# A change to a kernel

A Trainium2 kernel in Tile for eight cores. Each change is traced through the code before it is run; then its result is given, and at the end why.

## The inputs

From the reference program:

~~~python
kernel_name = 'mk_seq_postln_d2_jaxref_r8_e1a34d'
~~~

The reference program's inputs, by name, type and shape, before any split over the cores:

~~~text
L0_attn_x: bfloat16 [2, 512, 256]
L0_attn_Wq: bfloat16 [256, 256]
L0_attn_Wk: bfloat16 [256, 256]
L0_attn_Wv: bfloat16 [256, 256]
L0_attn_Wo: bfloat16 [256, 256]
L0_ffn_SU_ug: bfloat16 [256]
L0_ffn_SU_dp: bfloat16 [1024]
L0_ffn_Wscale_ug: bfloat16 [2048]
L0_ffn_Wscale_dp: bfloat16 [256]
L0_ffn_W_up: bfloat16 [1024, 256]
L0_ffn_W_gate: bfloat16 [1024, 256]
L0_ffn_W_down: bfloat16 [256, 1024]
L1_attn_w_qkv: bfloat16 [3072, 256]
L1_attn_w_out: bfloat16 [256, 2048]
L1_attn_q_norm_w: bfloat16 [64]
L1_attn_k_norm_w: bfloat16 [64]
L1_ffn_w_gate: bfloat16 [1024, 256]
L1_ffn_w_up: bfloat16 [1024, 256]
L1_ffn_w_down: bfloat16 [256, 1024]
~~~

## The kernel

This version passes the check below.

~~~python
import numpy as np
import ml_dtypes
from concourse import mybir
import concourse.bass as bass
BF = mybir.dt.bfloat16
F32 = mybir.dt.float32
I32 = mybir.dt.int32
A = mybir.AluOpType
AF = mybir.ActivationFunctionType
X = mybir.AxisListType.X
def input_shard_spec():
    return {"L0_attn_x": ("core_a", None, None)}
def _hadamard(n):
    h = np.ones((1, 1))
    while h.shape[0] < n:
        h = np.block([[h, h], [h, -h]])
    return h
def _tables():
    p = np.arange(128)
    cols = {}
    cols["ident"] = np.eye(128)
    cols["par"] = None
    cols["cmask"] = None
    cols["sel"] = np.stack([p < 64, p >= 64], 1) * 1.0
    cols["one"] = np.ones((128, 1))
    cols["pad"] = np.zeros((128, 1))
    cols["END1"] = np.zeros((128, 0))
    h = _hadamard(128)
    cols["h1024"] = np.concatenate([h / 32, -h / 32], 1)
    cols["h256"] = np.concatenate([h / 16, -h / 16], 1)
    m0 = []
    for c in range(4):
        q = np.arange(32)
        tok = 4 * q + c
        m0.append((p[:, None] <= tok[None, :]).astype(np.float64))
    cols["cmask"] = np.concatenate(m0, 1)
    i = (4 * np.arange(16)[None, :] + np.arange(4)[:, None]).reshape(-1)
    kp = np.concatenate([i, i + 64])[:, None]
    std = np.where((i[None, :] < kp) & (kp <= i[None, :] + 64), 0.0, -1e30)
    first = np.where(kp <= i[None, :], 0.0, -1e30)
    std2 = np.concatenate([std, std], 1)
    first2 = np.concatenate([first, first], 1)
    cols["wmask0"] = np.concatenate([first2, std2, std2, std2], 1)
    cols["wmask1"] = np.concatenate([std2] * 4, 1)
    par = ((p // 16) % 2)[:, None]
    cols["par"] = np.concatenate([(1 - par) * 0.25, par * 0.25], 1)
    inv = 1.0 / 10000.0 ** (np.arange(0, 64, 2) / 64.0)
    pos = (64 * np.arange(8)[:, None] + i[None, :]).reshape(-1)
    ang = pos[:, None] * inv[None, :]
    cos = np.concatenate([np.cos(ang), np.cos(ang)], 1).reshape(4, 128, 64).transpose(1, 0, 2)
    sin = np.concatenate([np.sin(ang), -np.sin(ang)], 1).reshape(4, 128, 64).transpose(1, 0, 2)
    cols["cos"] = cos.reshape(128, 256)
    cols["sin"] = sin.reshape(128, 256)
    off, at = {}, 0
    for k, v in cols.items():
        off[k] = (at, v.shape[1])
        at += v.shape[1]
    return np.concatenate(list(cols.values()), 1).astype(ml_dtypes.bfloat16), off
def kernel(tc, ins, outs):
    nc = tc.nc
    with (
        nc.allow_low_precision(reason="bf16 activations"),
        tc.sbuf_pool(name="w", bufs=1) as W,
        tc.sbuf_pool(name="r", bufs=3) as R,
        tc.psum_pool(name="pb", bufs=2) as PB,
        tc.psum_pool(name="pm", bufs=3) as PM,
        tc.psum_pool(name="pw", bufs=1) as PW,
        tc.manual_schedule(engines={mybir.EngineType.PE, mybir.EngineType.SP, mybir.EngineType.Pool}),
    ):
        _body(tc, nc, ins, outs[0], W, R, PB, PM, PW)
def _body(tc, nc, ins, out, W, R, PB, PM, PW):
    V, S, G, PE, SP = nc.vector, nc.scalar, nc.gpsimd, nc.tensor, nc.sync
    groups = [list(range(8))]
    def pm(dt=F32, n=512, name="pm"):
        return PM.tile([128, n], dt, name=name, tag="pm")
    def pb(name="pb"):
        return PB.tile([128, 2, 512], F32, name=name, tag="pb")
    wsrc_t = W.tile([128, 512], BF, name="wsrc_t")
    V.memset(wsrc_t[:], 0.0)
    wps = PW.tile([128, 512], F32, name="wps")
    def warm(n, cols=512):
        for _ in range(n):
            PE.matmul(wps[:, 0:cols], lhsT=wsrc_t[:, 0:128], rhs=wsrc_t[:, 0:cols], start=True, stop=True)
    x = ins["L0_attn_x"]
    xT = W.tile([128, 2, 512], BF, name="xT")
    SP.dma_start_transpose(out=xT[:], in_=x[0, :, :])
    def wload(key, rows, cols):
        t = W.tile([128, cols // 128, rows], BF, name="T_" + key)
        SP.dma_start_transpose(out=t[:], in_=ins[key][:, :])
        return t
    tab, off = _tables()
    dtab = nc.inline_tensor(tab)
    n1 = off["END1"][0]
    ct1 = W.tile([128, n1], BF, name="ct1")
    S.dma_start(out=ct1[:], in_=dtab[:, 0:n1])
    rows = W.tile([26, 128], BF, name="rows")
    S.dma_start(out=rows[0:2, :], in_=ins["L0_ffn_SU_ug"].rearrange("(k p) -> k p", p=128))
    S.dma_start(out=rows[2:10, :], in_=ins["L0_ffn_SU_dp"].rearrange("(k p) -> k p", p=128))
    S.dma_start(out=rows[10:26, :], in_=ins["L0_ffn_Wscale_ug"].rearrange("(k p) -> k p", p=128))
    wk = wload("L0_attn_Wk", 256, 256)
    wq = wload("L0_attn_Wq", 256, 256)
    wv = wload("L0_attn_Wv", 256, 256)
    wd0 = wload("L0_ffn_W_down", 256, 1024)
    ct2 = W.tile([128, tab.shape[1] - n1], BF, name="ct2")
    SP.dma_start(out=ct2[:], in_=dtab[:, n1:])
    wo = wload("L0_attn_Wo", 256, 256)
    wg0 = wload("L0_ffn_W_gate", 1024, 256)
    wu0 = wload("L0_ffn_W_up", 1024, 256)
    pid_sp = SP.partition_id()
    wqkv = W.tile([128, 2, 384], BF, name="wqkv")
    wsrc = ins["L1_attn_w_qkv"]
    SP.dma_start_transpose(out=wqkv[:, :, 0:256], in_=wsrc[bass.ds(pid_sp * 256, 256), :])
    SP.dma_start_transpose(out=wqkv[:, :, 256:320], in_=wsrc[bass.ds(pid_sp * 64 + 2048, 64), :])
    SP.dma_start_transpose(out=wqkv[:, :, 320:384], in_=wsrc[bass.ds(pid_sp * 64 + 2560, 64), :])
    wout = wload("L1_attn_w_out", 256, 2048)
    def C(k):
        a, n = off[k]
        if a < n1:
            return ct1[:, a : a + n]
        return ct2[:, a - n1 : a - n1 + n]
    ident = C("ident")
    def row(key, n, name):
        t = W.tile([128, n], BF, name=name)
        G.dma_start(out=t[:], in_=ins[key][:].partition_broadcast(128))
        return t
    ws_d = row("L0_ffn_Wscale_dp", 256, "ws_d")
    qnw = row("L1_attn_q_norm_w", 64, "qnw")
    knw = row("L1_attn_k_norm_w", 64, "knw")
    tenth = W.tile([128, 1], F32, name="tenth")
    V.memset(tenth[:], 0.1)
    neghalf = W.tile([128, 1], F32, name="neghalf")
    V.memset(neghalf[:], -0.5)
    v1 = W.tile([128, 4, 16, 17], BF, name="v1")
    G.memset(v1[:, :, :, 16:17], 1.0)
    wt = W.tile([128, 4, 16, 128], BF, name="wt")
    for j in range(1, 4):
        G.memset(wt[:, j, :, 0 : 32 * j], 0.0)
    va = [W.tile([128, 7, 65], BF, name="va%d" % b) for b in range(2)]
    for b in range(2):
        G.memset(va[b][:, :, 64:65], 1.0)
    pid_v = V.partition_id()
    cpos = V.snap(pid_v % 4)
    warm(9)
    xq = W.tile([128, 2, 128], BF, name="xq")
    V.tensor_copy(xq[:], xT[:].rearrange("p k (q c) -> p k q c", c=4)[:, :, :, bass.ds(cpos, 1)].rearrange("p k q c -> p k (q c)"))
    cmask = W.tile([128, 32], BF, name="cmask")
    V.tensor_copy(cmask[:], ct1[:, bass.ds(cpos * 32 + off["cmask"][0], 32)])
    par = W.tile([128, 2], F32, name="par")
    V.tensor_copy(par[:], C("par"))
    kT = W.tile([128, 2, 512], BF, name="kT")
    for oc in range(2):
        ps = pm()
        for k in range(2):
            PE.matmul(ps[:], lhsT=wk[:, k, 128 * oc : 128 * oc + 128], rhs=xT[:, k, :], start=k == 0, stop=k == 1)
        (S.copy if oc else V.tensor_copy)(kT[:, oc, :], ps[:])
    qbd = W.tile([128, 2, 2, 128], BF, name="qbd")
    ps = pm()
    for oc in range(2):
        for k in range(2):
            PE.matmul(ps[:, 128 * oc : 128 * oc + 128], lhsT=wq[:, k, 128 * oc : 128 * oc + 128], rhs=xq[:, k, :], start=k == 0, stop=k == 1)
    V.tensor_scalar(qbd[:, :, 0, :], ps[:, 0:256].rearrange("p (a q) -> p a q", a=2), par[:, 0:1], None, A.mult)
    S.mul(qbd[:, :, 1, :], ps[:, 0:256].rearrange("p (a q) -> p a q", a=2), par[:, 1:2])
    def vproj(half):
        ps = pm()
        for t in range(2):
            T = 2 * half + t
            for k in range(2):
                PE.matmul(ps[:, 256 * t : 256 * t + 256], lhsT=xT[:, k, 128 * T : 128 * T + 128], rhs=wv[:, k, :], start=k == 0, stop=k == 1)
        (S.copy if half else V.tensor_copy)(
            v1[:, 2 * half : 2 * half + 2, :, 0:16].rearrange("p t h d -> p (t h) d"), ps[:].rearrange("p (h d) -> p h d", d=16)
        )
    def scores(j):
        n = 128 - 32 * j
        for rp in range(2):
            ps = pb()
            for oc in range(2):
                for rr in range(2):
                    r = 2 * rp + rr
                    PE.matmul(
                        ps[:, rr, 2 * oc * n : 2 * oc * n + 2 * n],
                        lhsT=kT[32 * r : 32 * r + 32, oc, 128 * j : 128 * j + 128],
                        rhs=qbd[32 * r : 32 * r + 32, oc, :, 32 * j : 128],
                        start=True, stop=True,
                    )
            dst = wt[:, j, 8 * rp : 8 * rp + 8, 32 * j : 128].rearrange("p (r a) q -> p r a q", r=2)
            src = ps[:, :, 0 : 4 * n].rearrange("p r (a q) -> p r a q", a=4)
            if rp:
                V.tensor_scalar(dst, src, 0.1, 0.0, A.add, A.max)
            else:
                S.activation(dst, src, AF.Relu, bias=tenth[:, 0:1])
            dg = wt[:, j, 8 * rp : 8 * rp + 8, 32 * j : 32 * j + 32]
            (V if rp or j == 3 else G).tensor_tensor(dg, dg, cmask[:, None, :].to_broadcast((128, 8, 32)), A.mult)
    wdp = W.tile([128, 8, 256], BF, name="wdp")
    h1024 = C("h1024")
    def prep(pair):
        ps = pm()
        for t in range(2):
            o = 2 * pair + t
            for k in range(8):
                neg = 128 if bin(o & k).count("1") % 2 else 0
                PE.matmul(ps[:, 256 * t : 256 * t + 256], lhsT=h1024[:, neg : neg + 128], rhs=wd0[:, k, :], start=k == 0, stop=k == 7)
        for t in range(2):
            o = 2 * pair + t
            S.mul(wdp[:, o, :], ps[:, 256 * t : 256 * t + 256], s_all[:, o : o + 1])
            G.tensor_tensor(wdp[:, o, :], wdp[:, o, :], ws_d[:], A.mult)
    scores(0)
    vproj(0)
    vproj(1)
    scores(1)
    rps = pm(BF, 32, "rps")
    PE.transpose(rps[:, 0:26], rows[:], ident[0:26, 0:26])
    cols = W.tile([128, 26], F32, name="cols")
    S.copy(cols[:], rps[:, 0:26])
    su_ug, su_dp, ws_u, ws_g = cols[:, 0:2], cols[:, 2:10], cols[:, 10:18], cols[:, 18:26]
    half_g = W.tile([128, 8], F32, name="half_g")
    G.tensor_scalar(half_g[:], ws_g, 0.5, None, A.mult)
    s_all = W.tile([128, 8], F32, name="s_all")
    G.tensor_tensor(s_all[:], half_g[:], ws_u, A.mult)
    G.tensor_tensor(s_all[:], s_all[:], su_dp, A.mult)
    prep(0)
    scores(2)
    prep(1)
    scores(3)
    prep(2)
    av = pm()
    first = True
    for j in range(4):
        for h in range(16):
            oc, r, e = h // 8, (h // 2) % 4, h % 2
            PE.matmul(
                av[:, 17 * h : 17 * h + 17], lhsT=wt[:, j, 4 * r + 2 * oc + e, :], rhs=v1[:, j, h, :],
                start=first, stop=j == 3, skip_group_check=True,
            )
            first = False
    avv = av[:, 0:272].rearrange("p (h d) -> p h d", d=17)
    den = W.tile([128, 16], F32, name="den")
    V.tensor_scalar(den[:], avv[:, :, 16], 1e-6, None, A.add)
    V.reciprocal(den[:], den[:])
    at = W.tile([128, 16, 16], BF, name="at")
    V.tensor_tensor(at[:], avv[:, :, 0:16], den[:, :, None].to_broadcast((128, 16, 16)), A.mult)
    def transpose256(src, name):
        tp = pm(BF, 256, "tp")
        for k in range(2):
            PE.transpose(tp[:, 128 * k : 128 * k + 128], src[:, 128 * k : 128 * k + 128], ident)
        return tp
    def layernorm(y, name):
        st = R.tile([128, 6], F32, name="st")
        V.bn_stats(st[:], y)
        ag = R.tile([128, 2], F32, name="ag")
        V.bn_aggr(ag[:], st[:])
        ve = R.tile([128, 1], F32, name="ve")
        G.tensor_scalar(ve[:], ag[:, 1:2], 1e-5, None, A.add)
        rstd = R.tile([128, 1], F32, name="rstd")
        G.tensor_tensor(rstd[:], ve[:], neghalf[:], A.pow)
        xn = W.tile([128, 256], BF, name=name)
        V.tensor_scalar(xn[:], y, ag[:, 0:1], rstd[:, 0:1], A.subtract, A.mult)
        return xn
    prep(3)
    tp = transpose256(at[:].rearrange("p h d -> p (h d)"), "atT")
    atT = W.tile([128, 2, 128], BF, name="atT")
    V.tensor_copy(atT[:].rearrange("p k q -> p (k q)"), tp[:])
    y = pm()
    PE.matmul(y[:, 0:128], lhsT=xq[:, 0, :], rhs=ident, start=True, stop=False, skip_group_check=True)
    PE.matmul(y[:, 128:256], lhsT=xq[:, 1, :], rhs=ident, start=False, stop=False, skip_group_check=True)
    for k in range(2):
        PE.matmul(y[:, 0:256], lhsT=atT[:, k, :], rhs=wo[:, k, :], start=False, stop=k == 1, skip_group_check=True)
    warm(7)
    x1 = layernorm(y[:, 0:256], "x1")
    rc = W.tile([128, 4, 5, 64], BF, name="rc")
    rs = W.tile([128, 4, 5, 64], BF, name="rs")
    def rope_tables():
        for dst, k in ((rc, "cos"), (rs, "sin")):
            src = C(k).rearrange("p (t d) -> p t d", d=64)
            for h in range(5):
                w = qnw if h < 4 else knw
                G.tensor_tensor(dst[:, :, h, :], src, w[:, None, :].to_broadcast((128, 4, 64)), A.mult)
    tp = transpose256(x1[:], "x1T")
    x1s = W.tile([128, 2, 128], BF, name="x1s")
    V.tensor_scalar(x1s[:, 0, :], tp[:, 0:128], su_ug[:, 0:1], None, A.mult)
    S.mul(x1s[:, 1, :], tp[:, 128:256], su_ug[:, 1:2])
    h256 = C("h256")
    ps = pm()
    for o in range(2):
        for k in range(2):
            neg = 128 if (o and k) else 0
            PE.matmul(ps[:, 128 * o : 128 * o + 128], lhsT=h256[:, neg : neg + 128], rhs=x1s[:, k, :], start=k == 0, stop=k == 1)
    zT = W.tile([128, 2, 128], BF, name="zT")
    V.tensor_copy(zT[:, 0, :], ps[:, 0:128])
    S.copy(zT[:, 1, :], ps[:, 128:256])
    rope_tables()
    def ffn(wg, wu, wd, rhs, res, scaled, name):
        h = W.tile([128, 8, 128], BF, name=name)
        y = pm()[:, 0:256]
        PE.matmul(y[:], lhsT=ident, rhs=res[:], start=True, stop=False)
        for half in range(2):
            gu = pb()
            g, u = gu[:, 0, :], gu[:, 1, :]
            for w, ps in ((wg, g), (wu, u)):
                for i in range(4):
                    o = 128 * (4 * half + i)
                    for k in range(2):
                        PE.matmul(ps[:, 128 * i : 128 * i + 128], lhsT=w[:, k, o : o + 128], rhs=rhs[:, k, :], start=k == 0, stop=k == 1)
            t = R.tile([128, 512], F32, name="tanh")
            if scaled:
                for i in range(4):
                    S.activation(t[:, 128 * i : 128 * i + 128], g[:, 128 * i : 128 * i + 128], AF.Tanh, scale=half_g[:, 4 * half + i : 4 * half + i + 1])
            else:
                S.activation(t[:], g, AF.Tanh, scale=0.5)
            a = R.tile([128, 512], F32, name="silu")
            V.scalar_tensor_tensor(a[:], t[:], 1.0, g, A.add, A.mult)
            hh = h[:, 4 * half : 4 * half + 4, :].rearrange("p a q -> p (a q)")
            if scaled:
                V.tensor_tensor(hh, u, a[:], A.mult)
            else:
                V.scalar_tensor_tensor(hh, u, 0.5, a[:], A.mult, A.mult)
        warm(2)
        for k in range(4):
            PE.matmul(y[:], lhsT=h[:, k, :], rhs=wd[:, k, :], start=False, stop=False)
        warm(2)
        for k in range(4, 8):
            PE.matmul(y[:], lhsT=h[:, k, :], rhs=wd[:, k, :], start=False, stop=k == 7)
        warm(7)
        return y[:]
    x2 = layernorm(ffn(wg0, wu0, wdp, zT, x1, True, "h0"), "x2")
    tp = transpose256(x2[:], "x2T")
    x2T = W.tile([128, 2, 128], BF, name="x2T")
    V.tensor_copy(x2T[:].rearrange("p k q -> p (k q)"), tp[:])
    warm(10)
    x2a = W.tile([128, 8, 2, 128], BF, name="x2a")
    with tc.collective(replica_groups=groups, shared_outs=[x2a[:]], sems=1) as cc:
        cc.remote_dma_broadcast_einops(x2a[:], x2T[:], remote_sem=cc.sems[0], repeat="R p k f -> S p R k f")
        cc.wait_inc(cc.sems[0], 16, acquire=[x2a[:]])
    wg1 = wload("L1_ffn_w_gate", 1024, 256)
    wu1 = wload("L1_ffn_w_up", 1024, 256)
    wd1 = wload("L1_ffn_w_down", 256, 1024)
    xv = x2a[:].rearrange("p r k (m i) -> p r k m i", i=16)
    xc = W.tile([128, 2, 2, 512], BF, name="xc")
    for b in range(2):
        for k in range(2):
            eng = S.copy if (b, k) == (0, 1) else (G.tensor_copy if (b, k) == (1, 1) else V.tensor_copy)
            eng(xc[:, k, b, :].rearrange("p (m c i) -> p c m i", c=4, i=16), xv[:, 4 * b : 4 * b + 4, k, :, :])
    snd = W.tile([128, 8, 2, 8, 16], BF, name="snd")
    rrs, qks, tiles, sqs = [], [], {}, {}
    def p1(b):
        sq = W.tile([128, 3, 512], BF, name="sq%d" % b)
        ps = pb()
        pk = pm()
        for ch in range(3):
            dst, mm = (ps[:, ch, :], 128) if ch < 2 else (pk[0:64, :], 64)
            for k in range(2):
                PE.matmul(dst, lhsT=wqkv[:, k, 128 * ch : 128 * ch + mm], rhs=xc[:, k, b, :], start=k == 0, stop=k == 1)
        S.activation(sq[:, 0:2, :], ps[:], AF.Square)
        S.activation(sq[0:64, 2, :], pk[0:64, :], AF.Square)
        sqs[b] = sq
    def p2(b):
        sq = sqs[b]
        ps = pm()
        for T in range(4):
            t = slice(128 * T, 128 * T + 128)
            for ch in range(2):
                PE.matmul(ps[:, 5 * T + 2 * ch : 5 * T + 2 * ch + 2], lhsT=sq[:, ch, t], rhs=C("sel"), start=True, stop=True)
            PE.matmul(ps[:, 5 * T + 4 : 5 * T + 5], lhsT=sq[0:64, 2, t], rhs=C("one")[0:64, :], start=True, stop=True)
        ve = W.tile([128, 20], F32, name="ve%d" % b)
        V.tensor_scalar(ve[:], ps[:, 0:20], 1.0 / 64, 1e-6, A.mult, A.add)
        rr = W.tile([128, 20], F32, name="rr%d" % b)
        V.tensor_scalar(rr[:].bitcast(I32), ve[:].bitcast(I32), -0.5, 1597463007.0, A.mult, A.add)
        for _ in range(3):
            t1 = R.tile([128, 20], F32, name="nt")
            V.tensor_tensor(t1[:], rr[:], rr[:], A.mult)
            V.scalar_tensor_tensor(t1[:], t1[:], -0.5, ve[:], A.mult, A.mult)
            V.scalar_tensor_tensor(rr[:], t1[:], 1.5, rr[:], A.add, A.mult)
        rrs.append(rr)
        qks.append(W.tile([128, 3, 512], BF, name="qk%d" % b))
    def p3(n):
        b, T = divmod(n, 4)
        ps = pm()
        for k in range(2):
            PE.matmul(ps[:, 0:384], lhsT=xc[:, k, b, 128 * T : 128 * T + 128], rhs=wqkv[:, k, :], start=k == 0, stop=k == 1)
        qn = R.tile([128, 5, 64], BF, name="qn")
        V.tensor_tensor(qn[:], ps[:, 0:320].rearrange("p (h d) -> p h d", d=64), rrs[b][:, 5 * T : 5 * T + 5, None].to_broadcast((128, 5, 64)), A.mult)
        S.copy(va[b][:, T, 0:64], ps[:, 320:384])
        ta = R.tile([128, 5, 64], BF, name="ta")
        V.tensor_tensor(ta[:], qn[:], rc[:, T, :, :], A.mult)
        tb = R.tile([128, 5, 64], BF, name="tb")
        for hf in range(2):
            V.tensor_tensor(tb[:, :, 32 - 32 * hf : 64 - 32 * hf], qn[:, :, 32 * hf : 32 * hf + 32], rs[:, T, :, 32 * hf : 32 * hf + 32], A.mult)
        G.tensor_tensor(ta[:], ta[:], tb[:], A.add)
        tiles[n] = ta
    def vshift(b):
        ps = pm()
        for T in range(3):
            for k in range(2):
                PE.matmul(ps[:, 64 * T : 64 * T + 64], lhsT=xc[:, k, b, 128 * T + 64 : 128 * T + 192], rhs=wqkv[:, k, 320:384], start=k == 0, stop=k == 1)
        S.copy(va[b][:, 4:7, 0:64], ps[:, 0:192].rearrange("p (t d) -> p t d", d=64))
    def p4(n):
        b, T = divmod(n, 4)
        t = tiles.pop(n)
        ps = pm(BF, 384, "tqk")
        for h in range(2):
            PE.transpose(ps[:, 128 * h : 128 * h + 128], t[:, 2 * h : 2 * h + 2, :].rearrange("p h d -> p (h d)"), ident)
        for h in range(2):
            PE.transpose(ps[64 * h : 64 * h + 64, 256:384], t[:, 4, :], ident)
        S.copy(qks[b][:, :, 128 * T : 128 * T + 128], ps[:].rearrange("p (a q) -> p a q", a=3))
    pts, ons = {}, {}
    def sc(n):
        b, quad = divmod(n, 2)
        qk = qks[b]
        ps = pb()
        msk = C("wmask%d" % quad)
        for hp in range(2):
            PE.matmul(ps[:, hp, :], lhsT=ident, rhs=msk, start=True, stop=False, skip_group_check=True)
        for mm in range(4):
            for hp in range(2):
                m = 4 * quad + mm
                k0 = max(64 * (m - 1), 0)
                PE.matmul(
                    ps[:, hp, 128 * mm : 128 * mm + 128],
                    lhsT=qk[64 * hp : 64 * hp + 64, 2, k0 : k0 + 128],
                    rhs=qk[64 * hp : 64 * hp + 64, 0:2, 64 * m : 64 * m + 64],
                    start=False, stop=True, skip_group_check=True,
                )
        pt = R.tile([128, 2, 512], BF, name="pt")
        S.activation(pt[:], ps[:], AF.Exp, scale=0.125)
        pts[n] = pt
    def pv(n):
        b, quad = divmod(n, 2)
        pt = pts.pop(n)
        o = pb()
        for hp in range(2):
            for mm in range(4):
                m = 4 * quad + mm
                win = 0 if m == 0 else ((m - 1) // 2 if m % 2 else 4 + (m - 2) // 2)
                PE.matmul(o[:, hp, 65 * mm : 65 * mm + 65], lhsT=pt[:, hp, 128 * mm : 128 * mm + 128], rhs=va[b][:, win, :], start=True, stop=True)
        ov = o[:, :, 0:260].rearrange("p a (m d) -> p a m d", d=65)
        rd = R.tile([128, 2, 4], F32, name="rd")
        V.reciprocal(rd[:], ov[:, :, :, 64])
        on = R.tile([128, 4, 2, 64], BF, name="on")
        for hp in range(2):
            V.tensor_tensor(on[:, :, hp, :], ov[:, hp, :, 0:64], rd[:, hp, :, None].to_broadcast((128, 4, 64)), A.mult)
        ons[n] = on
    def tr(n):
        b, quad = divmod(n, 2)
        on = ons.pop(n)
        tp = pm(BF, 512, "otp")
        for mm in range(4):
            PE.transpose(tp[:, 128 * mm : 128 * mm + 128], on[:, mm, :, :].rearrange("p a d -> p (a d)"), ident)
        tv = tp[:].rearrange("p (m h c i) -> p h m c i", m=4, h=2, c=4)
        for h in range(2):
            S.copy(snd[:, 4 * b : 4 * b + 4, h, 4 * quad : 4 * quad + 4, :].rearrange("p c m i -> p m c i"), tv[:, h])
    p1(0)
    p1(1)
    p2(0)
    p2(1)
    p3(0)
    p3(1)
    p3(2)
    p4(0)
    p3(3)
    p4(1)
    p3(4)
    p4(2)
    p3(5)
    vshift(0)
    p4(3)
    p3(6)
    sc(0)
    p4(4)
    p3(7)
    sc(1)
    p4(5)
    vshift(1)
    pv(0)
    p4(6)
    tr(0)
    pv(1)
    p4(7)
    sc(2)
    tr(1)
    sc(3)
    pv(2)
    tr(2)
    pv(3)
    tr(3)
    warm(8)
    rcv = W.tile([128, 8, 2, 128], BF, name="rcv")
    with tc.collective(replica_groups=groups, shared_outs=[rcv[:]], sems=1) as cc:
        cc.remote_dma_broadcast_einops(
            rcv[:].rearrange("p r h q -> p r (h q)"), snd[:].rearrange("p s h m i -> p s (h m i)"),
            remote_sem=cc.sems[0], rearrange="R P S F -> S P R F",
        )
        cc.wait_inc(cc.sems[0], 16, acquire=[rcv[:]])
    y = pm()
    PE.matmul(y[:, 0:256], lhsT=ident, rhs=x2[:], start=True, stop=False)
    for r in range(8):
        for h in range(2):
            PE.matmul(y[:, 0:256], lhsT=rcv[:, r, h, :], rhs=wout[:, 2 * r + h, :], start=False, stop=(r == 7 and h == 1))
    warm(7)
    x3 = layernorm(y[:, 0:256], "x3")
    tp = transpose256(x3[:], "x3T")
    x3T = W.tile([128, 2, 128], BF, name="x3T")
    V.tensor_copy(x3T[:].rearrange("p k q -> p (k q)"), tp[:])
    x4 = layernorm(ffn(wg1, wu1, wd1, x3T, x3, False, "h1"), "x4")
    fin = W.tile([128, 8, 256], BF, name="fin")
    with tc.collective(replica_groups=groups, shared_outs=[fin[:]], sems=1) as cc:
        cc.remote_dma_broadcast_einops(fin[:], x4[:], remote_sem=cc.sems[0], repeat="R p f -> S p R f")
        cc.wait_inc(cc.sems[0], 16, acquire=[fin[:]])
    for b in range(2):
        (S if b else SP).dma_start(
            out=out[b].rearrange("(p c) d -> p (c d)", c=4),
            in_=fin[:, 4 * b : 4 * b + 4, :].rearrange("p c d -> p (c d)"),
        )
~~~

## The check

Each version is built for the chip and then run in the instruction-level simulator with its race detector on. The run must end, and the outputs must be finite and agree with the reference within bounds. A version can fail by a data race, a semaphore race, a deadlock, NaN or inf, wrong values, a read of memory that it has not written, or a refusal by the build. The simulator fills memory that was never written with NaN and refuses most reads of bytes that still belong to an earlier tile. Tile gives a tile its slot at its first write; tiles of one tag take their slots in the order in which the code first writes them, while other ready work may be reordered; a deadlock over slots is found when the kernel is built. The race detector takes semaphore waits and drains, with what follows from them, as order. Queue order serves between TensorE's matmuls and transposes, except in the row-tile case below; on another engine it does not order a compute instruction's write after an earlier compute instruction's read, whatever the distance. It also counts as data races, when nothing orders them, two engines on one PSUM bank and 32-partition quadrant, reads included; two matmuls from different row tiles of one tiling mode into one bank and quadrant; and two Pool instructions in which different Q7 cores both read or both write the same 16 partitions, the cores being counted from each operand's start partition. A wait on an engine's compute instruction covers its earlier compute instructions. Most reads of SBUF or PSUM bytes last written under another tensor's name are refused, padding included.

## Change 1, to the kernel above

~~~diff
--- before.py
+++ after.py
@@ -34,28 +34,22 @@
         tok = 4 * q + c
         m0.append((p[:, None] <= tok[None, :]).astype(np.float64))
     cols["cmask"] = np.concatenate(m0, 1)
-    i = (4 * np.arange(16)[None, :] + np.arange(4)[:, None]).reshape(-1)
-    kp = np.concatenate([i, i + 64])[:, None]
-    std = np.where((i[None, :] < kp) & (kp <= i[None, :] + 64), 0.0, -1e30)
-    first = np.where(kp <= i[None, :], 0.0, -1e30)
-    std2 = np.concatenate([std, std], 1)
-    first2 = np.concatenate([first, first], 1)
-    cols["wmask0"] = np.concatenate([first2, std2, std2, std2], 1)
-    cols["wmask1"] = np.concatenate([std2] * 4, 1)
+    kp, i = np.arange(128)[:, None], np.arange(64)[None, :]
+    std = np.where((i < kp) & (kp <= i + 64), 0.0, -1e30)
+    first = np.where((64 <= kp) & (kp <= i + 64), 0.0, -1e30)
+    cols["wmask"] = np.concatenate([first, std, std, std, std], 1)
     par = ((p // 16) % 2)[:, None]
     cols["par"] = np.concatenate([(1 - par) * 0.25, par * 0.25], 1)
-    inv = 1.0 / 10000.0 ** (np.arange(0, 64, 2) / 64.0)
-    pos = (64 * np.arange(8)[:, None] + i[None, :]).reshape(-1)
-    ang = pos[:, None] * inv[None, :]
-    cos = np.concatenate([np.cos(ang), np.cos(ang)], 1).reshape(4, 128, 64).transpose(1, 0, 2)
-    sin = np.concatenate([np.sin(ang), -np.sin(ang)], 1).reshape(4, 128, 64).transpose(1, 0, 2)
-    cols["cos"] = cos.reshape(128, 256)
-    cols["sin"] = sin.reshape(128, 256)
     off, at = {}, 0
     for k, v in cols.items():
         off[k] = (at, v.shape[1])
         at += v.shape[1]
     return np.concatenate(list(cols.values()), 1).astype(ml_dtypes.bfloat16), off
+def _rope_rows():
+    inv = 1.0 / 10000.0 ** (np.arange(0, 64, 2) / 64.0)
+    ang = np.arange(-64, 512)[:, None] * inv[None, :]
+    t = np.concatenate([np.cos(ang), np.cos(ang), np.sin(ang), -np.sin(ang)], 1)
+    return t.astype(ml_dtypes.bfloat16)
 def kernel(tc, ins, outs):
     nc = tc.nc
     with (
@@ -77,10 +71,10 @@
         return PB.tile([128, 2, 512], F32, name=name, tag="pb")
     wsrc_t = W.tile([128, 512], BF, name="wsrc_t")
     V.memset(wsrc_t[:], 0.0)
-    wps = PW.tile([128, 512], F32, name="wps")
+    spare = [PW.tile([128, 512], F32, name="wps", tag="wps")]
     def warm(n, cols=512):
         for _ in range(n):
-            PE.matmul(wps[:, 0:cols], lhsT=wsrc_t[:, 0:128], rhs=wsrc_t[:, 0:cols], start=True, stop=True)
+            PE.matmul(spare[-1][:, 0:cols], lhsT=wsrc_t[:, 0:128], rhs=wsrc_t[:, 0:cols], start=True, stop=True)
     x = ins["L0_attn_x"]
     xT = W.tile([128, 2, 512], BF, name="xT")
     SP.dma_start_transpose(out=xT[:], in_=x[0, :, :])
@@ -107,12 +101,13 @@
     wg0 = wload("L0_ffn_W_gate", 1024, 256)
     wu0 = wload("L0_ffn_W_up", 1024, 256)
     pid_sp = SP.partition_id()
-    wqkv = W.tile([128, 2, 384], BF, name="wqkv")
-    wsrc = ins["L1_attn_w_qkv"]
-    SP.dma_start_transpose(out=wqkv[:, :, 0:256], in_=wsrc[bass.ds(pid_sp * 256, 256), :])
-    SP.dma_start_transpose(out=wqkv[:, :, 256:320], in_=wsrc[bass.ds(pid_sp * 64 + 2048, 64), :])
-    SP.dma_start_transpose(out=wqkv[:, :, 320:384], in_=wsrc[bass.ds(pid_sp * 64 + 2560, 64), :])
-    wout = wload("L1_attn_w_out", 256, 2048)
+    c_sp = SP.snap(pid_sp % 4)
+    dtr = nc.inline_tensor(_rope_rows())
+    rtab = W.tile([128, 2, 128], BF, name="rtab")
+    SP.dma_start(out=rtab[:, 0, :], in_=dtr[bass.ds(c_sp * 128 + 64, 128), :])
+    for hf in range(2):
+        SP.dma_start(out=rtab[64 * hf : 64 * hf + 64, 1, :], in_=dtr[bass.ds(c_sp * 128, 64), :])
+    wqkv = wload("L1_attn_w_qkv", 3072, 256)
     def C(k):
         a, n = off[k]
         if a < n1:
@@ -128,6 +123,7 @@
     knw = row("L1_attn_k_norm_w", 64, "knw")
     tenth = W.tile([128, 1], F32, name="tenth")
     V.memset(tenth[:], 0.1)
+    SAFE = False
     neghalf = W.tile([128, 1], F32, name="neghalf")
     V.memset(neghalf[:], -0.5)
     v1 = W.tile([128, 4, 16, 17], BF, name="v1")
@@ -135,9 +131,11 @@
     wt = W.tile([128, 4, 16, 128], BF, name="wt")
     for j in range(1, 4):
         G.memset(wt[:, j, :, 0 : 32 * j], 0.0)
-    va = [W.tile([128, 7, 65], BF, name="va%d" % b) for b in range(2)]
-    for b in range(2):
-        G.memset(va[b][:, :, 64:65], 1.0)
+    vt = [W.tile([128, 8, 65], BF, name="vt%d" % t) for t in range(2)]
+    for t in range(2):
+        G.memset(vt[t][:, :, 64:65], 1.0)
+    x2p = W.tile([128, 2176], BF, name="x2p")
+    G.memset(x2p[:, 0:16], 0.0)
     pid_v = V.partition_id()
     cpos = V.snap(pid_v % 4)
     warm(9)
@@ -147,6 +145,8 @@
     V.tensor_copy(cmask[:], ct1[:, bass.ds(cpos * 32 + off["cmask"][0], 32)])
     par = W.tile([128, 2], F32, name="par")
     V.tensor_copy(par[:], C("par"))
+    wm = off["wmask"][0] - n1
+    masks = W.tile([128, 2, 4, 64], BF, name="masks")
     kT = W.tile([128, 2, 512], BF, name="kT")
     for oc in range(2):
         ps = pm()
@@ -248,13 +248,15 @@
         V.bn_stats(st[:], y)
         ag = R.tile([128, 2], F32, name="ag")
         V.bn_aggr(ag[:], st[:])
+        rstd = R.tile([128, 1], F32, name="rstd")
         ve = R.tile([128, 1], F32, name="ve")
         G.tensor_scalar(ve[:], ag[:, 1:2], 1e-5, None, A.add)
-        rstd = R.tile([128, 1], F32, name="rstd")
         G.tensor_tensor(rstd[:], ve[:], neghalf[:], A.pow)
         xn = W.tile([128, 256], BF, name=name)
         V.tensor_scalar(xn[:], y, ag[:, 0:1], rstd[:, 0:1], A.subtract, A.mult)
         return xn
+    V.tensor_copy(masks[:, 0], ct2[:, None, bass.ds(cpos * 64 + wm, 64)].to_broadcast((128, 4, 64)))
+    V.tensor_copy(masks[:, 1], C("wmask")[:, None, 256:320].to_broadcast((128, 4, 64)))
     prep(3)
     tp = transpose256(at[:].rearrange("p h d -> p (h d)"), "atT")
     atT = W.tile([128, 2, 128], BF, name="atT")
@@ -266,14 +268,16 @@
         PE.matmul(y[:, 0:256], lhsT=atT[:, k, :], rhs=wo[:, k, :], start=False, stop=k == 1, skip_group_check=True)
     warm(7)
     x1 = layernorm(y[:, 0:256], "x1")
-    rc = W.tile([128, 4, 5, 64], BF, name="rc")
-    rs = W.tile([128, 4, 5, 64], BF, name="rs")
+    rq = W.tile([128, 2, 64], BF, name="rq")
+    rk = W.tile([128, 2, 12, 64], BF, name="rk")
     def rope_tables():
-        for dst, k in ((rc, "cos"), (rs, "sin")):
-            src = C(k).rearrange("p (t d) -> p t d", d=64)
-            for h in range(5):
-                w = qnw if h < 4 else knw
-                G.tensor_tensor(dst[:, :, h, :], src, w[:, None, :].to_broadcast((128, 4, 64)), A.mult)
+        for cs in range(2):
+            own, ahead = rtab[:, 0, 64 * cs : 64 * cs + 64], rtab[:, 1, 64 * cs : 64 * cs + 64]
+            G.tensor_tensor(rq[:, cs, :], own, qnw[:], A.mult)
+            G.tensor_tensor(rk[:, cs, 0, :], own, knw[:], A.mult)
+            G.tensor_tensor(rk[:, cs, 8, :], ahead, knw[:], A.mult)
+            G.tensor_copy(rk[:, cs, 1:8, :], rk[:, cs, 0:1, :].to_broadcast((128, 7, 64)))
+            G.tensor_copy(rk[:, cs, 9:12, :], rk[:, cs, 8:9, :].to_broadcast((128, 3, 64)))
     tp = transpose256(x1[:], "x1T")
     x1s = W.tile([128, 2, 128], BF, name="x1s")
     V.tensor_scalar(x1s[:, 0, :], tp[:, 0:128], su_ug[:, 0:1], None, A.mult)
@@ -321,191 +325,248 @@
             PE.matmul(y[:], lhsT=h[:, k, :], rhs=wd[:, k, :], start=False, stop=k == 7)
         warm(7)
         return y[:]
+    x2a = x2p[:, 16:2064].rearrange("p (r k f) -> p r k f", r=8, k=2)
+    gather = tc.collective(replica_groups=groups, shared_outs=[x2a], sems=1)
+    cc = gather.__enter__()
     x2 = layernorm(ffn(wg0, wu0, wdp, zT, x1, True, "h0"), "x2")
     tp = transpose256(x2[:], "x2T")
     x2T = W.tile([128, 2, 128], BF, name="x2T")
     V.tensor_copy(x2T[:].rearrange("p k q -> p (k q)"), tp[:])
     warm(10)
-    x2a = W.tile([128, 8, 2, 128], BF, name="x2a")
-    with tc.collective(replica_groups=groups, shared_outs=[x2a[:]], sems=1) as cc:
-        cc.remote_dma_broadcast_einops(x2a[:], x2T[:], remote_sem=cc.sems[0], repeat="R p k f -> S p R k f")
-        cc.wait_inc(cc.sems[0], 16, acquire=[x2a[:]])
+    cc.remote_dma_broadcast_einops(x2a, x2T[:], remote_sem=cc.sems[0], repeat="R p k f -> S p R k f")
+    cc.wait_inc(cc.sems[0], 16, acquire=[x2a])
+    gather.__exit__(None, None, None)
+    wout = wload("L1_attn_w_out", 256, 2048)
     wg1 = wload("L1_ffn_w_gate", 1024, 256)
     wu1 = wload("L1_ffn_w_up", 1024, 256)
     wd1 = wload("L1_ffn_w_down", 256, 1024)
-    xv = x2a[:].rearrange("p r k (m i) -> p r k m i", i=16)
-    xc = W.tile([128, 2, 2, 512], BF, name="xc")
-    for b in range(2):
+    x2c = W.tile([128, 2, 192], BF, name="x2c")
+    pid_s = S.partition_id()
+    for k, eng, at in ((0, V, V.snap((pid_v // 4) * 1024 + cpos * 32)), (1, S, S.snap((pid_s // 4) * 1024 + (pid_s % 4) * 32))):
+        src = x2p[:, bass.ds(at, 1024)].rearrange("p (c k f) -> p c k f", c=4, k=2)[:, :, k, 0:48]
+        (eng.tensor_copy if eng is V else eng.copy)(x2c[:, k, :].rearrange("p (q c) -> p c q", c=4), src)
+    OWN, KEYS, VALS = slice(64, 192), 2048, 2560
+    def l1_attention(safe):
+        ss = {}
+        kq, qs = {}, {}
+        qkT = W.tile([128, 4, 704], BF, name="qkT")
+        oT = W.tile([128, 4, 4, 2, 64], BF, name="oT")
+        sqk = W.tile([128, 4, 192], BF, name="sqk")
+        def squares_k():
+            ps = pb()
+            for ch in range(4):
+                for k in range(2):
+                    PE.matmul(
+                        ps[:, ch // 2, 192 * (ch % 2) : 192 * (ch % 2) + 192], lhsT=wqkv[:, k, KEYS + 128 * ch : KEYS + 128 * ch + 128],
+                        rhs=x2c[:, k, :], start=k == 0, stop=k == 1,
+                    )
+            S.activation(sqk[:].rearrange("p (a b) t -> p a (b t)", a=2), ps[:, :, 0:384], AF.Square)
+        def squares_q(g):
+            sq = R.tile([128, 4, 128], BF, name="sq")
+            ps = pm()
+            for ch in range(4):
+                for k in range(2):
+                    o = 512 * g + 128 * ch
+                    PE.matmul(ps[:, 128 * ch : 128 * ch + 128], lhsT=wqkv[:, k, o : o + 128], rhs=x2c[:, k, OWN], start=k == 0, stop=k == 1)
+            S.activation(sq[:].rearrange("p a t -> p (a t)"), ps[:], AF.Square)
+            qs[g] = sq
+        def sums_k(ps):
+            sel = C("sel")
+            for ch in range(4):
+                PE.matmul(ps[:, 2 * ch : 2 * ch + 2], lhsT=sqk[:, ch, OWN], rhs=sel, start=True, stop=True)
+            for ch in range(4):
+                o = 64 * (ch // 2)
+                PE.matmul(ps[o : o + 64, 8 + 2 * (ch % 2) : 10 + 2 * (ch % 2)], lhsT=sqk[:, ch, 0:64], rhs=sel, start=True, stop=True)
+        def sums_q(ps, g, at):
+            for ch in range(4):
+                PE.matmul(ps[:, at + 2 * ch : at + 2 * ch + 2], lhsT=qs[g][:, ch, :], rhs=C("sel"), start=True, stop=True)
+        def rsqrt(ps, n, name):
+            ve = W.tile([128, n], F32, name="ve" + name)
+            V.tensor_scalar(ve[:], ps[:, 0:n], 1.0 / 64, 1e-6, A.mult, A.add)
+            rr = W.tile([128, n], F32, name="rr" + name)
+            V.tensor_scalar(rr[:].bitcast(I32), ve[:].bitcast(I32), -0.5, 1597463007.0, A.mult, A.add)
+            for _ in range(2):
+                t1 = R.tile([128, n], F32, name="nt" + name)
+                V.tensor_tensor(t1[:], rr[:], rr[:], A.mult)
+                V.scalar_tensor_tensor(t1[:], t1[:], -0.5, ve[:], A.mult, A.mult)
+                V.scalar_tensor_tensor(rr[:], t1[:], 1.5, rr[:], A.add, A.mult)
+            return rr
+        def proj_k():
+            ps = pb()
+            for k in range(2):
+                PE.matmul(ps[:, 0, :], lhsT=x2c[:, k, OWN], rhs=wqkv[:, k, KEYS : KEYS + 512], start=k == 0, stop=k == 1)
+            for k in range(2):
+                for hf in range(2):
+                    o = KEYS + 256 * hf
+                    PE.matmul(
+                        ps[64 * hf : 64 * hf + 64, 1, 0:256], lhsT=x2c[:, k, 0:64], rhs=wqkv[:, k, o : o + 256],
+                        start=k == 0, stop=k == 1, skip_group_check=True,
+                    )
+            return ps
+        def rope(dst, src, cos, sin, n, name):
+            ta = R.tile([128, n, 64], BF, name="ta" + name)
+            V.tensor_tensor(ta[:], src[:], cos, A.mult)
+            tb = R.tile([128, n, 64], BF, name="tb" + name)
+            for hf in range(2):
+                V.tensor_tensor(tb[:, :, 32 - 32 * hf : 64 - 32 * hf], src[:, :, 32 * hf : 32 * hf + 32], sin[:, :, 32 * hf : 32 * hf + 32], A.mult)
+            return ta, tb
+        def rope_k(ps, rr):
+            kn = W.tile([128, 12, 64], BF, name="kn")
+            V.tensor_tensor(
+                kn[:], ps[:].rearrange("p a f -> p (a f)")[:, 0:768].rearrange("p (h d) -> p h d", d=64),
+                rr[:, 0:12, None].to_broadcast((128, 12, 64)), A.mult,
+            )
+            ta, tb = rope(None, kn, rk[:, 0], rk[:, 1], 12, "k")
+            ko = W.tile([128, 12, 64], BF, name="ko")
+            V.tensor_tensor(ko[:], ta[:], tb[:], A.add)
+            kq["k"] = ko
+        def proj_q(g):
+            ps = pm()
+            for k in range(2):
+                PE.matmul(ps[:], lhsT=x2c[:, k, OWN], rhs=wqkv[:, k, 512 * g : 512 * g + 512], start=k == 0, stop=k == 1)
+            return ps
+        def rope_q(g, ps, rr):
+            qn = R.tile([128, 8, 64], BF, name="qn")
+            V.tensor_tensor(qn[:], ps[:].rearrange("p (h d) -> p h d", d=64), rr[:, :, None].to_broadcast((128, 8, 64)), A.mult)
+            ta, tb = rope(None, qn, rq[:, 0:1, :].to_broadcast((128, 8, 64)), rq[:, 1:2, :].to_broadcast((128, 8, 64)), 8, "q")
+            qo = R.tile([128, 4, 2, 64], BF, name="qo")
+            dst = qo[:].rearrange("p (b a) h d -> p h a b d", b=2)
+            av, bv = (t[:].rearrange("p (h a b) d -> p h a b d", h=2, a=2) for t in (ta, tb))
+            for hp in range(2):
+                G.tensor_tensor(dst[:, hp], av[:, hp], bv[:, hp], A.add)
+            kq[g] = qo
+        def turn(g):
+            ps = pm(BF, 704, "tqk")
+            ko, qo = kq["k"], kq[g]
+            hf = 64 * (g // 2)
+            PE.transpose(
+                ps[:, 512:576], ko[hf : hf + 64, 8 + 2 * (g % 2) : 10 + 2 * (g % 2), :].rearrange("p h d -> p (h d)"), ident[hf : hf + 64, hf : hf + 64]
+            )
+            PE.transpose(ps[:, 576:704], ko[:, 2 * g : 2 * g + 2, :].rearrange("p h d -> p (h d)"), ident)
+            for s in range(4):
+                PE.transpose(ps[:, 128 * s : 128 * s + 128], qo[:, s, :, :].rearrange("p h d -> p (h d)"), ident)
+            S.copy(qkT[:, g, :], ps[:])
+        def values(t):
+            ps = pm()
+            for k in range(2):
+                PE.matmul(ps[:], lhsT=x2c[:, k, 64 * t : 64 * t + 128], rhs=wqkv[:, k, VALS : VALS + 512], start=k == 0, stop=k == 1)
+            S.copy(vt[t][:, :, 0:64], ps[:].rearrange("p (h d) -> p h d", d=64))
+        pts, ons = {}, {}
+        def scores1(g):
+            ps = pb()
+            for hp in range(2):
+                PE.matmul(ps[:, hp, :], lhsT=ident, rhs=masks[:].rearrange("p t a q -> p (t a q)"), start=True, stop=False, skip_group_check=True)
+            qv = qkT[:, g, 0:512].rearrange("p (s q) -> p s q", s=4)
+            for t in range(2):
+                for hp in range(2):
+                    part = slice(64 * hp, 64 * hp + 64)
+                    PE.matmul(
+                        ps[:, hp, 256 * t : 256 * t + 256], lhsT=qkT[part, g, 512 + 64 * t : 640 + 64 * t], rhs=qv[part, :, 64 * t : 64 * t + 64],
+                        start=False, stop=True, skip_group_check=True,
+                    )
+            if safe:
+                raw = R.tile([128, 2, 512], BF, name="raw")
+                S.copy(raw[:], ps[:])
+                for t in range(2):
+                    tp = pm(BF, 512, "tsc")
+                    for i in range(4):
+                        PE.transpose(tp[:, 128 * i : 128 * i + 128], raw[:, t, 128 * i : 128 * i + 128], ident)
+                    mx = R.tile([128, 4], F32, name="mx")
+                    V.tensor_reduce(mx[:], tp[:].rearrange("p (a k) -> p a k", a=4), X, A.max)
+                    neg = R.tile([128, 4, 128], BF, name="neg")
+                    V.tensor_scalar(neg[:], mx[:, :, None].to_broadcast((128, 4, 128)), -1.0, None, A.mult)
+                    for i in range(4):
+                        PE.matmul(ps[:, t, 128 * i : 128 * i + 128], lhsT=neg[:, i, :], rhs=ident, start=False, stop=True, skip_group_check=True)
+            pt = R.tile([128, 2, 512], BF, name="pt")
+            S.activation(pt[:], ps[:], AF.Exp, scale=0.125)
+            pts[g] = pt
+        def mix(g):
+            pt = pts.pop(g)
+            o = pb()
+            for t in range(2):
+                for a in range(4):
+                    PE.matmul(o[:, t, 65 * a : 65 * a + 65], lhsT=pt[:, a // 2, 256 * t + 128 * (a % 2) : 256 * t + 128 * (a % 2) + 128], rhs=vt[t][:, 2 * g + a // 2, :], start=True, stop=True)
+            ov = o[:, :, 0:260].rearrange("p t (a d) -> p t a d", d=65)
+            rd = R.tile([128, 2, 4], F32, name="rd")
+            V.reciprocal(rd[:], ov[:, :, :, 64])
+            on = R.tile([128, 2, 4, 64], BF, name="on")
+            V.tensor_tensor(on[:], ov[:, :, :, 0:64], rd[:, :, :, None].to_broadcast((128, 2, 4, 64)), A.mult)
+            ons[g] = on
+        def back(g):
+            on = ons.pop(g)
+            tp = pm(BF, 512, "otp")
+            for t in range(2):
+                for hp in range(2):
+                    o = 256 * t + 128 * hp
+                    PE.transpose(tp[:, o : o + 128], on[:, t, 2 * hp : 2 * hp + 2, :].rearrange("p a d -> p (a d)"), ident)
+            S.copy(oT[:, g].rearrange("p c t q -> p t c q"), tp[:].rearrange("p (t c q) -> p t c q", t=2, c=4))
+        y = PW.tile([128, 512], F32, name="l1y", tag="wps")[:, 0:256]
+        def out_proj(g):
+            for c in range(4):
+                PE.matmul(
+                    y, lhsT=oT[:, g, c].rearrange("p t q -> p (t q)"), rhs=wout[:, 4 * g + c, :],
+                    start=False, stop=(g == 3 and c == 3), skip_group_check=True,
+                )
+        squares_k()
+        squares_q(0)
+        squares_q(1)
+        pk = proj_k()
+        psA = pm()
+        sums_k(psA)
+        sums_q(psA, 0, 12)
+        rA = rsqrt(psA, 20, "A")
+        rope_k(pk, rA)
+        q0 = proj_q(0)
+        squares_q(2)
+        rope_q(0, q0, rA[:, 12:20])
+        psB = pm()
+        squares_q(3)
+        for g in range(1, 4):
+            sums_q(psB, g, 8 * g - 8)
+        rB = rsqrt(psB, 24, "B")
+        q1 = proj_q(1)
+        rope_q(1, q1, rB[:, 0:8])
+        values(0)
+        values(1)
+        turn(0)
+        q2 = proj_q(2)
+        rope_q(2, q2, rB[:, 8:16])
         for k in range(2):
-            eng = S.copy if (b, k) == (0, 1) else (G.tensor_copy if (b, k) == (1, 1) else V.tensor_copy)
-            eng(xc[:, k, b, :].rearrange("p (m c i) -> p c m i", c=4, i=16), xv[:, 4 * b : 4 * b + 4, k, :, :])
-    snd = W.tile([128, 8, 2, 8, 16], BF, name="snd")
-    rrs, qks, tiles, sqs = [], [], {}, {}
-    def p1(b):
-        sq = W.tile([128, 3, 512], BF, name="sq%d" % b)
-        ps = pb()
-        pk = pm()
-        for ch in range(3):
-            dst, mm = (ps[:, ch, :], 128) if ch < 2 else (pk[0:64, :], 64)
-            for k in range(2):
-                PE.matmul(dst, lhsT=wqkv[:, k, 128 * ch : 128 * ch + mm], rhs=xc[:, k, b, :], start=k == 0, stop=k == 1)
-        S.activation(sq[:, 0:2, :], ps[:], AF.Square)
-        S.activation(sq[0:64, 2, :], pk[0:64, :], AF.Square)
-        sqs[b] = sq
-    def p2(b):
-        sq = sqs[b]
-        ps = pm()
-        for T in range(4):
-            t = slice(128 * T, 128 * T + 128)
-            for ch in range(2):
-                PE.matmul(ps[:, 5 * T + 2 * ch : 5 * T + 2 * ch + 2], lhsT=sq[:, ch, t], rhs=C("sel"), start=True, stop=True)
-            PE.matmul(ps[:, 5 * T + 4 : 5 * T + 5], lhsT=sq[0:64, 2, t], rhs=C("one")[0:64, :], start=True, stop=True)
-        ve = W.tile([128, 20], F32, name="ve%d" % b)
-        V.tensor_scalar(ve[:], ps[:, 0:20], 1.0 / 64, 1e-6, A.mult, A.add)
-        rr = W.tile([128, 20], F32, name="rr%d" % b)
-        V.tensor_scalar(rr[:].bitcast(I32), ve[:].bitcast(I32), -0.5, 1597463007.0, A.mult, A.add)
-        for _ in range(3):
-            t1 = R.tile([128, 20], F32, name="nt")
-            V.tensor_tensor(t1[:], rr[:], rr[:], A.mult)
-            V.scalar_tensor_tensor(t1[:], t1[:], -0.5, ve[:], A.mult, A.mult)
-            V.scalar_tensor_tensor(rr[:], t1[:], 1.5, rr[:], A.add, A.mult)
-        rrs.append(rr)
-        qks.append(W.tile([128, 3, 512], BF, name="qk%d" % b))
-    def p3(n):
-        b, T = divmod(n, 4)
-        ps = pm()
-        for k in range(2):
-            PE.matmul(ps[:, 0:384], lhsT=xc[:, k, b, 128 * T : 128 * T + 128], rhs=wqkv[:, k, :], start=k == 0, stop=k == 1)
-        qn = R.tile([128, 5, 64], BF, name="qn")
-        V.tensor_tensor(qn[:], ps[:, 0:320].rearrange("p (h d) -> p h d", d=64), rrs[b][:, 5 * T : 5 * T + 5, None].to_broadcast((128, 5, 64)), A.mult)
-        S.copy(va[b][:, T, 0:64], ps[:, 320:384])
-        ta = R.tile([128, 5, 64], BF, name="ta")
-        V.tensor_tensor(ta[:], qn[:], rc[:, T, :, :], A.mult)
-        tb = R.tile([128, 5, 64], BF, name="tb")
-        for hf in range(2):
-            V.tensor_tensor(tb[:, :, 32 - 32 * hf : 64 - 32 * hf], qn[:, :, 32 * hf : 32 * hf + 32], rs[:, T, :, 32 * hf : 32 * hf + 32], A.mult)
-        G.tensor_tensor(ta[:], ta[:], tb[:], A.add)
-        tiles[n] = ta
-    def vshift(b):
-        ps = pm()
-        for T in range(3):
-            for k in range(2):
-                PE.matmul(ps[:, 64 * T : 64 * T + 64], lhsT=xc[:, k, b, 128 * T + 64 : 128 * T + 192], rhs=wqkv[:, k, 320:384], start=k == 0, stop=k == 1)
-        S.copy(va[b][:, 4:7, 0:64], ps[:, 0:192].rearrange("p (t d) -> p t d", d=64))
-    def p4(n):
-        b, T = divmod(n, 4)
-        t = tiles.pop(n)
-        ps = pm(BF, 384, "tqk")
-        for h in range(2):
-            PE.transpose(ps[:, 128 * h : 128 * h + 128], t[:, 2 * h : 2 * h + 2, :].rearrange("p h d -> p (h d)"), ident)
-        for h in range(2):
-            PE.transpose(ps[64 * h : 64 * h + 64, 256:384], t[:, 4, :], ident)
-        S.copy(qks[b][:, :, 128 * T : 128 * T + 128], ps[:].rearrange("p (a q) -> p a q", a=3))
-    pts, ons = {}, {}
-    def sc(n):
-        b, quad = divmod(n, 2)
-        qk = qks[b]
-        ps = pb()
-        msk = C("wmask%d" % quad)
-        for hp in range(2):
-            PE.matmul(ps[:, hp, :], lhsT=ident, rhs=msk, start=True, stop=False, skip_group_check=True)
-        for mm in range(4):
-            for hp in range(2):
-                m = 4 * quad + mm
-                k0 = max(64 * (m - 1), 0)
-                PE.matmul(
-                    ps[:, hp, 128 * mm : 128 * mm + 128],
-                    lhsT=qk[64 * hp : 64 * hp + 64, 2, k0 : k0 + 128],
-                    rhs=qk[64 * hp : 64 * hp + 64, 0:2, 64 * m : 64 * m + 64],
-                    start=False, stop=True, skip_group_check=True,
-                )
-        pt = R.tile([128, 2, 512], BF, name="pt")
-        S.activation(pt[:], ps[:], AF.Exp, scale=0.125)
-        pts[n] = pt
-    def pv(n):
-        b, quad = divmod(n, 2)
-        pt = pts.pop(n)
-        o = pb()
-        for hp in range(2):
-            for mm in range(4):
-                m = 4 * quad + mm
-                win = 0 if m == 0 else ((m - 1) // 2 if m % 2 else 4 + (m - 2) // 2)
-                PE.matmul(o[:, hp, 65 * mm : 65 * mm + 65], lhsT=pt[:, hp, 128 * mm : 128 * mm + 128], rhs=va[b][:, win, :], start=True, stop=True)
-        ov = o[:, :, 0:260].rearrange("p a (m d) -> p a m d", d=65)
-        rd = R.tile([128, 2, 4], F32, name="rd")
-        V.reciprocal(rd[:], ov[:, :, :, 64])
-        on = R.tile([128, 4, 2, 64], BF, name="on")
-        for hp in range(2):
-            V.tensor_tensor(on[:, :, hp, :], ov[:, hp, :, 0:64], rd[:, hp, :, None].to_broadcast((128, 4, 64)), A.mult)
-        ons[n] = on
-    def tr(n):
-        b, quad = divmod(n, 2)
-        on = ons.pop(n)
-        tp = pm(BF, 512, "otp")
-        for mm in range(4):
-            PE.transpose(tp[:, 128 * mm : 128 * mm + 128], on[:, mm, :, :].rearrange("p a d -> p (a d)"), ident)
-        tv = tp[:].rearrange("p (m h c i) -> p h m c i", m=4, h=2, c=4)
-        for h in range(2):
-            S.copy(snd[:, 4 * b : 4 * b + 4, h, 4 * quad : 4 * quad + 4, :].rearrange("p c m i -> p m c i"), tv[:, h])
-    p1(0)
-    p1(1)
-    p2(0)
-    p2(1)
-    p3(0)
-    p3(1)
-    p3(2)
-    p4(0)
-    p3(3)
-    p4(1)
-    p3(4)
-    p4(2)
-    p3(5)
-    vshift(0)
-    p4(3)
-    p3(6)
-    sc(0)
-    p4(4)
-    p3(7)
-    sc(1)
-    p4(5)
-    vshift(1)
-    pv(0)
-    p4(6)
-    tr(0)
-    pv(1)
-    p4(7)
-    sc(2)
-    tr(1)
-    sc(3)
-    pv(2)
-    tr(2)
-    pv(3)
-    tr(3)
-    warm(8)
-    rcv = W.tile([128, 8, 2, 128], BF, name="rcv")
-    with tc.collective(replica_groups=groups, shared_outs=[rcv[:]], sems=1) as cc:
-        cc.remote_dma_broadcast_einops(
-            rcv[:].rearrange("p r h q -> p r (h q)"), snd[:].rearrange("p s h m i -> p s (h m i)"),
-            remote_sem=cc.sems[0], rearrange="R P S F -> S P R F",
-        )
-        cc.wait_inc(cc.sems[0], 16, acquire=[rcv[:]])
-    y = pm()
-    PE.matmul(y[:, 0:256], lhsT=ident, rhs=x2[:], start=True, stop=False)
-    for r in range(8):
-        for h in range(2):
-            PE.matmul(y[:, 0:256], lhsT=rcv[:, r, h, :], rhs=wout[:, 2 * r + h, :], start=False, stop=(r == 7 and h == 1))
-    warm(7)
-    x3 = layernorm(y[:, 0:256], "x3")
+            PE.matmul(y[:, 128 * k : 128 * k + 128], lhsT=x2c[:, k, OWN], rhs=ident, start=k == 0, stop=False, skip_group_check=True)
+        scores1(0)
+        turn(1)
+        q3 = proj_q(3)
+        rope_q(3, q3, rB[:, 16:24])
+        mix(0)
+        scores1(1)
+        turn(2)
+        back(0)
+        mix(1)
+        scores1(2)
+        out_proj(0)
+        turn(3)
+        back(1)
+        mix(2)
+        scores1(3)
+        out_proj(1)
+        back(2)
+        mix(3)
+        out_proj(2)
+        back(3)
+        out_proj(3)
+        return y
+    y = l1_attention(SAFE)
+    spare.append(pm(name="wps1"))
+    warm(6)
+    x3 = layernorm(y, "x3")
     tp = transpose256(x3[:], "x3T")
     x3T = W.tile([128, 2, 128], BF, name="x3T")
     V.tensor_copy(x3T[:].rearrange("p k q -> p (k q)"), tp[:])
-    x4 = layernorm(ffn(wg1, wu1, wd1, x3T, x3, False, "h1"), "x4")
+    y = ffn(wg1, wu1, wd1, x3T, x3, False, "h1")
     fin = W.tile([128, 8, 256], BF, name="fin")
     with tc.collective(replica_groups=groups, shared_outs=[fin[:]], sems=1) as cc:
+        x4 = layernorm(y, "x4")
         cc.remote_dma_broadcast_einops(fin[:], x4[:], remote_sem=cc.sems[0], repeat="R p f -> S p R f")
         cc.wait_inc(cc.sems[0], 16, acquire=[fin[:]])
     for b in range(2):
-        (S if b else SP).dma_start(
-            out=out[b].rearrange("(p c) d -> p (c d)", c=4),
-            in_=fin[:, 4 * b : 4 * b + 4, :].rearrange("p c d -> p (c d)"),
-        )
+        (S if b else SP).dma_start(out=out[b].rearrange("(r p) d -> p r d", p=128), in_=fin[:, 4 * b : 4 * b + 4, :])
~~~

### Trace

1. Hunks in order.
- `_tables`: `wmask0/1`, `cos` and `sin` go; `wmask` (320 columns) and `_rope_rows` [576, 256] arrive.
- `spare` list: `wps` gets tag "wps" in PW (bufs=1).
- SP loads: `rtab`, and the whole of `wqkv` [128,2,3072]; `wout` moves later.
- `vt`, `x2p` [128,2176] with a memset of columns 0:16; `masks`.
- `layernorm`: two tile() calls swapped; mask copies; `rq`/`rk` tables.
- Gather entered before the first ffn; `x2c` picked out of `x2p` at a register offset.
- L1 attention per core over its own 128 tokens; the second collective goes; `l1y` in tag "wps"; `wps1` in tag "pm"; output layout changed.

2. Tables. Removing cos/sin leaves `wmask` last in `ct2`. `bass.ds(cpos * 64 + wm, 64)` ends at most at wm+256, inside 320. cpos 0 gives `first`, 1 to 3 give `std`. With keys beginning 64 tokens before the query block, query i sits at key index i+64, so `i < kp <= i+64` is the old window. `first` keeps kp>=64. Both agree with the old masks, whose m=0 block started its keys at 0.

3. `rtab`. Row n of `dtr` is position n-64. Own rows start at 128c+64, giving position 128c; the last ends at 384+64+128=576, the table's height. The other half holds positions 128c-64 to 128c-1, on both partition halves, so all of `rtab` is written before Pool reads it. Its 256-wide rows need a check: `cos,cos,sin,-sin` are 32 each, so the table is 128 wide and step 1's 256 is wrong. `rtab[..., 1, :]` of 128 then matches.

4. `wqkv`: the old row offsets 2048 and 2560 with 8 heads of 64 give 3072 rows, so the load fits the tensor. The tile is 12 KiB per partition. `rcv`, `snd` and `xc` leave; the total is far from the limit.

5. Gather into `x2p`. Does the picked view read unwritten bytes? Column = 16+256r+128k+q. With at = 1024b+32c the view reads at+256c'+128k+f, f<48, so q = 32c-16+f, and the token is 4q+c' from 128c-64 to 128c+127. The largest column is 1120+768+128+47=2063; written columns are 0:2064. The slice itself ends at 2144, inside 2176. For c=0 the first 16 q fall in the preceding block or in the zeroed 0:16: finite, and masked. `"p (q c) -> p c q"` stores token order 4f+c', 192 columns. Correct.

6. Early entry. Can a peer write `x2a` too soon? Between `gather.__enter__()` and `wait_inc(... acquire=[x2a])` nothing local touches columns 16:2064; the memset covers only 0:16. `x2c` reads come after the acquire in the trace, on V and S, overlapping `x2a`. Transposes that follow (`wout`, `wg1`...) are traced after the wait; Tile serialises transposes against remote sends. The earlier SP transposes wait on nothing from the collective, so no cycle. How entry is lowered is not printed.

7. Squares and sums. `squares_k` writes 192-column groups at 0 and 192 of two banks; each group closes before the next start clears bits. `sums_k`: own heads 0..7 in columns 0:8; the earlier 64 tokens give heads 0..3 on partitions 0:64 and 4..7 on 64:128, columns 8:12. `proj_k` places previous keys the same way (`o = KEYS + 256*hf`). Its interleaved k/hf groups share a bank, but the PSUM page of the Trainium skill makes the zero region bank by quadrant, and the halves are quadrants 0-1 and 2-3, so k=1 accumulates. `sums_q` fills 12:20; all 20 columns of `psA` are written before `ps[:, 0:n]`, and 24 in `psB`. Two Newton steps from the 3.4% seed leave about 5e-6, below bf16.

8. Head orders. `qo` slot s=2b+a holds head 4h+2a+b, so slots are heads 0,2,1,3 per kv head, and 8 q heads per g belong to kv heads 2g, 2g+1. `mix` a=0 puts slots 0,1 (heads 0,2) on partition halves, a=1 heads 1,3. `back` transposes the pair (a=0,1): column half 0 carries heads 0,1 and half 1 heads 2,3. So `oT[:, g, c]` is heads 8g+2c, 8g+2c+1, which is `wout[:, 4*g + c]`. For hp=1 it is heads 4,5 and 6,7. Correct.

9. Keys. `turn(g)`: g=2 takes partitions 64:128, heads 8,9, i.e. kv 4,5; g=3 heads 10,11, kv 6,7. `qkT` 512:576 is previous, 576:704 own; window t starts at 512+64t. `vt[t]` uses tokens 64t..64t+127. Matching. 704 bf16 is 1408 bytes, within a bank. Row tiles: one 64-row transpose per `turn` tile, followed by 128-row ones, hence never two row tiles of one mode in one such tile. In `scores1` row tile 64hp writes bank hp only.

10. `l1y`. PW has one slot; `l1y` is first written after the last `spare[0]` warm, and no warm runs inside `l1_attention`. k=0 starts and clears the bank; k=1 at 128:256 finds clear bits and overwrites; `out_proj` adds. Only 0:256 is read, all written under that name.

11. Slots. pm: `psB` is called before `squares_q(3)` but written after, so order is q0, sq2, sq3, psB. sq3 needs `psA` or an earlier slot freed by V or S, none of which waits on later PE work. `sq` has 3 buffers; the fourth needs `sums_q(0)`, already earlier on PE. `qo(3)` needs `turn(0)`, earlier. pb alternates scores and mix; Exp and `on` free them. After attention `wps1` holds one pm slot, `tp` and the ffn's `y` the other two; all fit. PSUM total is 4+3+1 banks.

12. Pool. New Pool operands are SBUF and start at partition 0 over 128, so each Q7 core meets only its own partitions. `rk` copies read what the same cores wrote. `dst[:, hp]` is three free dims.

13. Output. L1 leaves rank 4b+c with tokens 128c+p, and `"(r p) d -> p r d"` with p=128 stores that. Residual `x2c[:, k, OWN]` through `ident` is these same tokens. `x4` inside the collective is written before the broadcast; `fin` is untouched locally until its acquire. The later assignment to `at` rebinds a name whose tile has no more uses.

14. Weighing. No fault was met. The riskiest access is the register-offset read of `x2p`, closed by its top column 2063 and by `acquire=[x2a]`; the remaining doubt is the manual `__enter__` and partial-tile shared output, whose lowering is not printed. Forecast: the change passes.

Verdict before the run: it passes the check (chance of passing: 80 in 100).

### Result

The version passed the check.

## Why change 1 passed

A near version deadlocked:

~~~text
concourse.bass_interp.DeadlockException: Deadlock detected!
Tile l1y_610 (needed by I-786, InstMatmult from kernel.py::535) is waiting for a slot of tag 'wps' of pool 'pw' (bufs=1); all of that tag's slots are held by wps_113.
If the tiles on a line above must be live at the same time, raise bufs= for their tag or give some of them another tag.
Core 0, ins I-787, InstMatmult from kernel.py::535 deadlocked waiting for instruction I-786, InstMatmult from kernel.py::535 to start in instruction I-787
Core 0, ins I-789, InstMatmult from kernel.py::458 deadlocked waiting for instruction I-787, InstMatmult from kernel.py::535 to start in instruction I-789
[cut]
~~~

From that version to this one (the hunks that bear on the fault; 5 others are left out):

~~~diff
--- before.py
+++ after.py
@@ -72,8 +72,8 @@
     wsrc_t = W.tile([128, 512], BF, name="wsrc_t")
     V.memset(wsrc_t[:], 0.0)
-    wps = PW.tile([128, 512], F32, name="wps", tag="wps")
+    spare = [PW.tile([128, 512], F32, name="wps", tag="wps")]
     def warm(n, cols=512):
         for _ in range(n):
-            PE.matmul(wps[:, 0:cols], lhsT=wsrc_t[:, 0:128], rhs=wsrc_t[:, 0:cols], start=True, stop=True)
+            PE.matmul(spare[-1][:, 0:cols], lhsT=wsrc_t[:, 0:128], rhs=wsrc_t[:, 0:cols], start=True, stop=True)
     x = ins["L0_attn_x"]
     xT = W.tile([128, 2, 512], BF, name="xT")
@@ -557,4 +557,6 @@
         return y
     y = l1_attention(SAFE)
+    spare.append(pm(name="wps1"))
+    warm(6)
     x3 = layernorm(y, "x3")
     tp = transpose256(x3[:], "x3T")
~~~

The change is most exposed at `y = PW.tile([128, 512], F32, name="l1y", tag="wps")[:, 0:256]`. Tag "wps" has one slot, taken first by the warm-up tile.

The deciding rule comes from the message: a tile's first write waits while that tag's slots are all held. Tile releases a tile's slot only after every access to that tile, so the earlier tile can give its slot back only after its last access.

In the near version `warm` always wrote `wps`. The second `ffn`, which calls `warm(2)`, `warm(2)` and `warm(7)`, therefore still needed `wps` after `l1y`. Those matmuls read only `wsrc_t`, but they are written after the writes of `l1y`, and the kernel's `tc.manual_schedule` lists `mybir.EngineType.PE`, which keeps TensorE's instructions in the order written, so they cannot run first and free the slot. The message shows the wait: `l1y_610`, needed by I-786, waits for a slot while `wps_113` holds the only one, and I-787 and I-789 wait behind it.

Here `spare` makes the target replaceable, and `spare.append(pm(name="wps1"))` sends every warm matmul after `l1_attention` to a "pm" tile. The last access to the first tile is then `warm(10)`, before `l1y` is written, so the slot frees. `wps1` keeps one of three "pm" slots to the end. The other two serve `tp` and the `y` of the second `ffn`.

The trace in hindsight. The forecast was right. Step 10 decided it: `l1y` is first written "after the last `spare[0]` warm". Step 11 adds that `wps1` then sits in "pm". Neither says outright that the second `ffn` warms again, which is the danger the near version met.

Step 1 is false in "`_rope_rows` [576, 256]": four 32-wide pieces give 128 columns, as step 3 corrects. The other numbers recount, among them top column 2063, 1408 bytes and 4+3+1 banks.

Step 6 rested on the lowering of the early `__enter__`, which is not printed. The pass settles in the simulator the doubt of step 14 over manual entry and the partial-tile shared output; a chip was not run.

To carry over. When a new tile takes over a one-slot tag, list every access to the old tile after the new tile's first write, including those inside helpers that capture it. Each that cannot run before that write must be gone or redirected to a slot that is free, unless `bufs=` is raised for the tag or one of the tiles gets another tag.
